# A change to a kernel

A Trainium2 kernel in raw Bass. Each change is traced through the code before it is run; then its result is given, and at the end why.

## The inputs

From the reference program:

~~~python
kernel_name = 'mk_adj_resnorm_d4_adj_r2_d38b7b'
~~~

The reference program's inputs, by name, type and shape:

~~~text
x: float32 [4096, 128]
adj: float32 [4096, 4096]
L0_gnn_W1: float32 [128, 128]
L0_gnn_b1: float32 [128]
L0_gnn_W2: float32 [128, 128]
L0_gnn_b2: float32 [128]
L1_gnn_Wq: float32 [128, 128]
L1_gnn_bq: float32 [128]
L1_gnn_Wk: float32 [128, 128]
L1_gnn_bk: float32 [128]
L1_gnn_Wv: float32 [128, 128]
L1_gnn_bv: float32 [128]
L1_gnn_Ws: float32 [128, 128]
L1_gnn_bs: float32 [128]
L1_gnn_Wb: float32 [384, 1]
L2_gnn_W: float32 [128, 128]
L2_gnn_b: float32 [128]
L3_gnn_d_list: float32 [3, 4096]
L3_gnn_weight: float32 [128, 128]
L3_gnn_filt: float32 [3, 4096]
L3_gnn_bias: float32 [128]
~~~

## The kernel

This version passes the check below. Parts that the changes do not touch are left out, as marked.

~~~python
from contextlib import ExitStack
import concourse.bass as bass
from concourse import mybir
from concourse.alu_op_type import AluOpType as ALU
ds = bass.ds
N, F, P = 4096, 128, 128
NB = N // P
CH = 512
BPC = CH // P
NCH = N // CH
TQ = 4
TC = NB // TQ
K_NEAR = 4
HEADS, C = 4, 32
JD = 3
LN_EPS = 1e-5
SPLIT = 64.0
MASKED = -1e30
# ... lines 19 to 28 stand in the diff
        self.eng, self.sem, self.base, self.turn, self.n = eng, sem, 0, None, 0
    def link(self, ins):
        self.n += 1
        ins.then_inc(self.sem, 1)
        self.eng.wait_ge(self.sem, self.value())
    def value(self):
        if self.turn is None:
            return self.base + self.n
        i, first, per_turn = self.turn
        return i * per_turn + (self.base + self.n - first * per_turn)
    def enter(self, i, first, per_turn):
        self.base, self.n, self.turn = self.base + self.n, 0, (i, first, per_turn)
# ... lines 41 to 44 left out
def graph_layers_kernel(nc, x, adj, W1, b1, W2, b2, Wq, bq, Wk, bk, Wv, bv, Ws, bs, Wb, Wh, bh,
# ... lines 46 to 48 left out
    X_AX = mybir.AxisListType.X
# ... lines 50 to 52 left out
    with ctx:
        def sb(name, shape, dt=f32):
            return ctx.enter_context(nc.sbuf_tensor(name, shape, dt))
        def sem(name):
            return ctx.enter_context(nc.semaphore(name))
        RES = TQ - 1
        xres = sb("xres", [P, NB * F])
# ... lines 60 to 62 left out
        adj_rows = sb("adj_rows", [P, N])
        maskb = sb("maskb", [P, 2, N], bf16)
        yT_sb = sb("yT_sb", [P, 2, CH])
        ident = sb("ident", [P, P])
# ... lines 67 to 69 left out
        wq4 = sb("wq4", [P, HEADS, 4, C])
        wk4 = sb("wk4", [P, HEADS, 4, C])
        bq4 = sb("bq4", [P, HEADS])
        bk4 = sb("bk4", [P, HEADS])
        bias_sb = sb("bias_sb", [P, 6, F])
        wb_sb = sb("wb_sb", [P, 3 * F])
# ... lines 76 to 105 left out
        gat = adj_rows[:, 0:2 * K_NEAR * F].rearrange("p (s n f) -> p s n f", s=2, n=K_NEAR)
        near_u = adj_rows[:, 2 * CH:4 * CH].rearrange("p (b f) -> p b f", f=F)
        e_tx = sb("e_tx", [P, 2 * CH])
        e_t, e_exp = e_tx[:, 0:CH], e_tx[:, CH:2 * CH]
        e_cq = sb("e_cq", [P, 2 * CH])
        e_c, e_q = e_cq[:, 0:CH], e_cq[:, CH:2 * CH]
# ... lines 112 to 114 left out
        oc = sb("oc", [P, 2, CH])
        xst = sb("xst", [P, 2, F])
        xTst = sb("xTst", [P, 2, P])
# ... lines 118 to 125 stand in the diff
        den4 = sb("den4", [P, HEADS])
        rden4 = sb("rden4", [P, HEADS])
        oTs = sb("oTs", [P, HEADS, P])
        cat = e_tx[:, 0:6 * F].rearrange("p (s n) -> p s n", s=2)
        cat_t = oc[:, 0, 0:3 * F]
        gate_z = sb("gate_z", [P, 1])
        gate_e = sb("gate_e", [P, 1])
        gate_b = sb("gate_b", [P, 1])
        att = sb("att", [P, F])
        xr_new = oc[:, 1, 0:F]
        o_sum = oc[:, 1, F:2 * F]
        st6 = sb("st6", [P, 6])
        mv = sb("mv", [P, 2])
        a_std = sb("a_std", [P, 1])
        a_rstd = sb("a_rstd", [P, 1])
        PS = ctx.enter_context(nc.psum_tensor("PS", [P, 8 * CH], f32))
        def bank(b):
            return PS[:, b * CH:(b + 1) * CH]
# ... lines 144 to 152 left out
        kst = R2[:, :].bitcast(f16).rearrange("p (h n) -> p h n", h=HEADS)
        key_rows = [tiles[:, 2, :], tiles[:, 3, :]]
        att_w = [tiles[:, h, :] for h in range(HEADS)]
        V = XA
        W_1, W_2, W_H, W_F, W_Q, W_K, W_V, W_S = (w_sb[:, i, :] for i in range(8))
        B_1, B_2, B_H, B_F, B_V, B_S = (bias_sb[:, i, :] for i in range(6))
# ... lines 159 to 164 left out
        def over_features(vec, n=BPC, f=F):
            return vec.unsqueeze(2).to_broadcast([P, n, f])
# ... lines 167 to 216 left out
        k_stacked = sem("k_stacked")
        mask_rows_in = sem("mask_rows_in")
        mask_ready = sem("mask_ready")
        xst_ready = sem("xst_ready")
        xT_turned = sem("xT_turned")
        xT_copied = sem("xT_copied")
        xr_ready = sem("xr_ready")
        xr_taken = sem("xr_taken")
        q_ready = sem("q_ready")
        q_halved = sem("q_halved")
        q_stacked = sem("q_stacked")
        s_ready = sem("s_ready")
        s_taken = sem("s_taken")
        max_ready = sem("max_ready")
        exp_done = sem("exp_done")
        pt_ready = sem("pt_ready")
        pt_by_act = sem("pt_by_act")
        pt_by_dve = sem("pt_by_dve")
        o_ready = sem("o_ready")
        o_copied = sem("o_copied")
        o_turned = sem("o_turned")
        gate_in = sem("gate_in")
        gate_exp = sem("gate_exp")
        avar_ready = sem("avar_ready")
        astd_ready = sem("astd_ready")
        att_done = sem("att_done")
        passed = sem("passed")
        act_link = sem("act_link")
# ... lines 245 to 264 left out
        def apart(eng):
            eng.sem_inc(passed, 1)
        block = ctx.enter_context(nc.Block())
        @block.sync
        def _(sp):
# ... lines 270 to 272 left out
            def load_rows(j, q):
                src = adj[ds(j * CH, CH), q * TC * P:(q + 1) * TC * P]
# ... lines 275 to 288 left out
            def load_tile(j, q):
                sp.dma_start(tiles16[:, q, :, :, :].rearrange("p a c n -> p (a c n)"),
                             adjT[ds((j * TQ + q) * P, P), :]).then_inc(tile_in[q], 16)
            def slot_free(k, j, q):
                if q < RES:
                    sp.wait_ge(tile_used[q], j + (loads_before(k, q) - (1 if is_kept(k, q) else 0)))
                else:
                    sp.wait_ge(y_ready, j + NCH * k)
# ... lines 297 to 302 left out
            sp.wait_ge(bank_turned, (NCH * TQ - 1) * TC)
            sp.wait_ge(rows_summed, NCH * TQ - 1)
            sp.wait_ge(adjT_out[0], 16)
            load_tile(0, 0)
            sp.wait_ge(bank_turned, NCH * TQ * TC)
            sp.wait_ge(rows_summed, NCH * TQ)
            sp.wait_ge(adjT_out[1], 16)
            load_tile(0, 1)
            for i in range(2):
                sp.wait_ge(adjT_out[i], 16 * NCH * TQ // 2)
                load_tile(0, 2 + i)
            load_rest(K_AGG1)
            for q in range(TQ):
                slot_free(K_AGG2, 0, q)
                if q >= 2:
                    sp.wait_ge(near_found, NB)
                load_tile(0, q)
            load_rest(K_AGG2)
            def load_mask_rows(b):
                sp.dma_start(adj_rows[:, :], adj[ds(b * P, P), :]).then_inc(mask_rows_in, 16)
            sp.wait_ge(att_done, 1)
            load_mask_rows(0)
            with sp.Fori(1, NB) as b:
                sp.wait_ge(mask_ready, b)
                apart(sp)
                load_mask_rows(b)
            def keep_tile(q):
                sp.dma_start(kept[q].rearrange("p a c n -> p (a c n)"), adjT[q * P:(q + 1) * P, :])\
# ... lines 331 to 337 stand in the diff
            for k in (K_HOP1, K_HOP2, K_FRM1, K_FRM2):
                slot_free(k, 0, RES)
                load_tile(0, RES)
                load_rest(k)
            for s in range(2):
                sp.wait_ge(out_stored[s], 16 * NCH // 2)
        @block.gpsimd
        def _(pool):
            pool.memset(ident[:, :], 0.0).then_inc(made, 1)
            pool.wait_ge(made, 1)
            pool.affine_select(out=ident[:, :], in_=ident[:, :], compare_op=ALU.not_equal, fill=1.0,
                               base=0, pattern=[[-1, P]], channel_multiplier=1).then_inc(made, 1)
            fills = [(eps_ln, LN_EPS), (zero1, 0.0), (neg_half, -0.5 * SPLIT ** 2), (ones3, 1.0)]
            fills += [(lo_q[C * r:C * (r + 1)], -1.0 if r >= 2 else 0.0) for r in range(4)]
            fills += [(lo_k[C * r:C * (r + 1)], -1.0 if r % 2 else 0.0) for r in range(4)]
# ... lines 353 to 356 left out
            def gather(b, s):
# ... lines 358 to 360 left out
                apart(pool)
# ... lines 362 to 371 left out
                    pool.wait_ge(u_ready, b - 1)
                    pool.wait_ge(rows_gathered[s], i * (16 * K_NEAR))
                    gather(b, s)
# ... lines 375 to 386 stand in the diff
            pe.wait_ge(fs_summed, 1)
            pe.transpose(PS[:, 0:NB], frm_t[:, 0, :], ident[0:NB, 0:NB]).then_inc(fs_turned, 1)
            pe.wait_ge(deg_ready, 1)
            def turn_tile(j, q, first):
                pe.wait_ge(rows_in[q % 2], j * 32 + 16 * (q // 2 + 1))
                for c in range(TC):
                    if not first:
                        pe.wait_ge(bank_split, j * (TQ * TC) + ((q - 1) * TC + c + 1))
                    for b in range(BPC):
                        src = tiles[:, q % 2, (b * TC + c) * P:(b * TC + c + 1) * P]
                        ins = pe.transpose(PS[:, c * CH + b * P:c * CH + (b + 1) * P], src, ident[:, :])
                    ins.then_inc(bank_turned, 1)
            def turn_chunk(j, first):
                for q in range(TQ):
                    turn_tile(j, q, first and q == 0)
# ... lines 402 to 405 left out
            def product(k):
                X = operand_of[k]
                first_c = NCH * k
                def quarter(j, s, q, head):
# ... lines 410 to 418 left out
                    for c in range(TC):
# ... lines 420 to 424 left out
                        ins = pe.matmul(bank(s), x_lo, t_hi, start=False,
                                        stop=(m == NB - 1 and k != K_AGG2), skip_group_check=True)
                    if q == RES:
                        if k != K_AGG2:
                            ins.then_inc(y_ready, 1)
# ... lines 430 to 480 left out
            def keys(b, first):
                z_hi, z_lo = (part[:, ds(b * P, P)] for part in zT)
                for g in range(NG):
                    if not first:
                        pe.wait_ge(keys_copied, b * NG + (g + 1 - NG))
                    for h in range(GRP // CH):
# ... lines 487 to 491 left out
                        ins = pe.matmul(PS[:, o:o + CH], ones3[:, :], sq3[:, o:o + CH], start=False,
                                        stop=True)
                    ins.then_inc(keys_ready, 1)
# ... lines 495 to 497 left out
            pe.wait_ge(keys_copied, NB * NG)
            product(K_AGG2)
            def kv_chunk(j, s, first):
                pe.wait_ge(kx_staged, j + 1)
                for b in range(BPC):
                    ins = pe.transpose(bank(4 + s)[:, b * P:(b + 1) * P], oc[:, s, b * P:(b + 1) * P],
                                       ident[:, :])
                ins.then_inc(kx_turned, 1)
# ... lines 506 to 508 left out
                for b in range(BPC):
                    ins = pe.matmul(bank(6 + s)[:, b * P:(b + 1) * P], yT_sb[:, s, b * P:(b + 1) * P],
                                    W_V, start=True, stop=True)
                ins.then_inc(v_ready, 1)
                for h in range(HEADS):
                    if not (first and s == 0):
                        pe.wait_ge(k_halved, j * HEADS + (h + 1 - HEADS))
                    pe.matmul(bank(h), wk4[:, h, :, :].rearrange("p r c -> p (r c)"), yT_sb[:, s, :],
                              start=True, stop=True).then_inc(k_ready, 1)
            pe.wait_ge(att_done, 1)
            kv_chunk(0, 0, True)
            kv_chunk(1, 1, True)
            with pe.Fori(1, NCH // 2) as i:
                kv_chunk(i * 2, 0, False)
# ... lines 523 to 615 stand in the diff
            with pe.Fori(1, NB // 2 - 1) as i:
                for s in range(2):
                    for h in range(HEADS):
                        phase(i * 2 + s, s, h, True, True, True)
# ... lines 620 to 626 stand in the diff
        @block.scalar
        def _(act):
            chain = Count(act, act_link)
            act.wait_ge(made, N_MADE)
            def store_tile(t, q):
                act.wait_ge(bank_split, t * TC + TC)
                act.dma_start(adjT[ds(t * P, P), :],
                              tiles16[:, 2 + q % 2, :, :, :].rearrange("p a c n -> p (a c n)"))\
                    .then_inc(adjT_out[q % 2], 16)
            def copy_tile(j, q, first, fresh):
                if not fresh:
                    act.wait_ge(adjT_out[q % 2], j * 32 + 16 * (q // 2))
                for c in range(TC):
                    act.wait_ge(bank_turned, j * (TQ * TC) + (q * TC + c + 1))
                    act.activation(tiles16[:, 2 + q % 2, 0, c, :], bank(c), ACT.Copy, scale=SPLIT)\
# ... lines 642 to 651 left out
            act.activation(deg[:, :], rowsum[:, :], ACT.Sqrt, bias=zero1[:, :]).then_inc(deg_root, 1)
            def product(k):
                first_c = NCH * k
                def chunk(j, s, n_ln, n_sw):
# ... lines 656 to 658 left out
                    if k == K_AGG1:
# ... lines 660 to 665 left out
                        act.sem_inc(zT_ready, 1)
# ... lines 667 to 670 left out
                    if k in (K_AGG2, K_HOP2, K_FRM2):
                        act.wait_ge(var_ready, j + (n_ln + 1))
                        act.activation(e_std[:, :], e_var[:, :], ACT.Sqrt, scale=1.0 / F,
                                       bias=eps_ln[:, :]).then_inc(std_ready, 1)
# ... lines 675 to 684 left out
            def keys(b, s, first):
                if not first:
                    act.wait_ge(near_found, b - 1)
                for g in range(NG):
                    act.wait_ge(keys_ready, b * NG + (g + 1))
                    act.activation(key_rows[s][:, g * GRP:(g + 1) * GRP], PS[:, g * GRP:(g + 1) * GRP],
                                   ACT.Copy).then_inc(keys_copied, 1)
# ... lines 692 to 699 left out
            act.activation(near_t[:, :], near_s[:, :], ACT.Sqrt, bias=zero1[:, :]).then_inc(s_near, 1)
# ... lines 701 to 704 left out
            act.activation(deg[:, :], rdeg2[:, :], ACT.Sqrt, bias=zero1[:, :]).then_inc(deg2_root, 1)
# ... lines 706 to 709 left out
            def kv_chunk(j, s, first):
                act.wait_ge(kx_turned, j + 1)
                if not first:
                    act.wait_ge(k_ready, j * HEADS - HEADS)
                act.activation(yT_sb[:, s, :], bank(4 + s), ACT.Copy).then_inc(kx_copied, 1)
                for h in range(HEADS):
                    r = h % 2
# ... lines 717 to 723 stand in the diff
                                   scale=SPLIT)\
                        .then_inc(k_halved, 1)
            khi = maskb[:, 0, 0:2 * CH].bitcast(f16).rearrange("p (r n) -> p r n", r=2)
            kv_chunk(0, 0, True)
            kv_chunk(1, 1, True)
# ... lines 729 to 744 stand in the diff
                    ins = act.activation(q_hi[:, hh, :], src, ACT.Identity, bias=bq4[:, h:h + 1],
                                   scale=SPLIT)
                ins.then_inc(q_halved, 1)
            def exponentials(v, s, h, i):
                if i == 0:
                    act.wait_ge(max_ready, v + 1)
                w = att_w[h][:, i * EXP:(i + 1) * EXP]
                act.activation(w, w, ACT.Exp, bias=nbias[:, h:h + 1], scale=ATT_SCALE / SPLIT ** 2,
# ... lines 753 to 762 stand in the diff
                act.activation(gate_e[:, :], gate_z[:, :], ACT.Exp, scale=-1.0, bias=zero1[:, :])\
                    .then_inc(gate_exp, 1)
            def root(b):
                act.wait_ge(avar_ready, b + 1)
                act.activation(a_std[:, :], mv[:, 1:2], ACT.Sqrt, bias=eps_ln[:, :]).then_inc(astd_ready, 1)
# ... lines 768 to 793 stand in the diff
                for h in range(HEADS):
                    phase(s, s, h, s > 0, True)
            with act.Fori(1, NB // 2 - 1) as i:
                for s in range(2):
                    for h in range(HEADS):
                        phase(i * 2 + s, s, h, True, True)
# ... lines 800 to 806 stand in the diff
                product(k)
        @block.vector
        def _(dve):
            chain = Count(dve, dve_link)
            link = chain.link
            dve.wait_ge(consts_in, N_CONSTS)
            dve.wait_ge(made, N_MADE)
            link(dve.tensor_tensor(frm_t[:, :, :], frm[:, 0, :, :], frm[:, 1, :, :], ALU.mult))
            link(dve.tensor_tensor(frm_t[:, :, :], frm_t[:, :, :], frm[:, 0, :, :], ALU.mult))
            link(dve.tensor_tensor(frm_t[:, 0, :], frm_t[:, 0, :], frm_t[:, 1, :], ALU.add))
            dve.tensor_tensor(frm_t[:, 0, :], frm_t[:, 0, :], frm_t[:, 2, :], ALU.add).then_inc(fs_summed, 1)
            for h in range(HEADS):
                for w4, w in ((wq4, W_Q), (wk4, W_K)):
                    link(dve.tensor_copy(w4[:, h, :, :], w[:, C * h:C * (h + 1)].unsqueeze(1)
# ... lines 821 to 824 left out
            dve.tensor_copy(fscale[:, :], PS[:, 0:NB]).then_inc(deg_ready, 1)
# ... lines 826 to 831 left out
            def sum_rows(j, q):
                dve.wait_ge(rows_in[q % 2], j * 32 + 16 * (q // 2 + 1))
                dve.tensor_reduce(rs_part[:, q, ds(j * BPC, BPC)],
                                  tiles[:, q % 2, :].rearrange("p (b m) -> p b m", b=BPC),
                                  X_AX, ALU.add).then_inc(rows_summed, 1)
# ... lines 837 to 845 left out
            def split(k, j, src):
                hi, lo = (part[:, ds(j * CH, CH)] for part in operand_of[k])
                link(dve.tensor_scalar(hi, src, SPLIT, None, ALU.mult))
                dve.scalar_tensor_tensor(lo, src, SPLIT, hi, ALU.mult, ALU.subtract).then_inc(x_ready[k], 1)
# ... lines 850 to 974 left out
            def search(b, s):
                dve.wait_ge(keys_copied, b * NG + NG)
# ... lines 977 to 991 left out
            dve.tensor_scalar(near_s[:, :], near_s[:, :], 0.0, 1e-10, ALU.max, ALU.add).then_inc(d_near, 1)
            dve.wait_ge(s_near, 2)
            link(dve.tensor_reduce(rdeg2[:, :], ns, X_AX, ALU.add))
            dve.tensor_tensor(rdeg2[:, :], rdeg2[:, :], rowsum[:, :], ALU.add).then_inc(deg2_ready, 1)
            link(dve.tensor_scalar(near_s[:, :], near_s[:, :], SPLIT ** 2, None, ALU.mult))
            dve.wait_ge(deg2_root, 1)
            link(dve.reciprocal(rdeg2[:, :], deg[:, :]))
            scale_x(K_AGG2, rdeg2)
            product(K_AGG2)
            khi = maskb[:, 0, 0:2 * CH].bitcast(f16).rearrange("p (r n) -> p r n", r=2)
            def stage_chunk(j, s):
                dve.tensor_copy(oc[:, s, :], xres[:, ds(j * CH, CH)]).then_inc(kx_staged, 1)
            def kv_chunk(j, s, nxt):
                if nxt:
# ... lines 1006 to 1008 left out
                dve.tensor_tensor(by_block(V[:, ds(j * CH, CH)]), by_block(bank(6 + s)), over_blocks(B_V),
                                  ALU.add).then_inc(v_taken, 1)
# ... lines 1011 to 1017 stand in the diff
                kv_chunk(i * 2, 0, True)
                kv_chunk(i * 2 + 1, 1, True)
# ... lines 1020 to 1039 stand in the diff
            def stack_queries(b, s, pr):
# ... lines 1041 to 1129 stand in the diff
            chain.leave(NB // 2 - 2)
# ... lines 1131 to 1139 stand in the diff
            for k in (K_HOP1, K_HOP2, K_FRM1, K_FRM2):
                product(k)
_INS = ['x', 'adj', 'L0_gnn_W1', 'L0_gnn_b1', 'L0_gnn_W2', 'L0_gnn_b2', 'L1_gnn_Wq', 'L1_gnn_bq',
# ... lines 1143 to 1163 left out
~~~

## The check

Each version is built for the chip and then run in the instruction-level simulator with its race detector on. The run must end, and the outputs must be finite and agree with the reference within bounds. A version can fail by a data race, a semaphore race, a deadlock, NaN or inf, wrong values, a read of memory that it has not written, or a refusal by the build. The simulator fills memory that was never written with NaN and refuses most reads of bytes that still belong to an earlier tile. The race detector takes semaphore waits and drains, with what follows from them, as order. Queue order serves between TensorE's matmuls and transposes, except in the row-tile case below; on another engine it does not order a compute instruction's write after an earlier compute instruction's read, whatever the distance. It also counts as data races, when nothing orders them, two engines on one PSUM bank and 32-partition quadrant, reads included; two matmuls from different row tiles of one tiling mode into one bank and quadrant; and two Pool instructions in which different Q7 cores both read or both write the same 16 partitions, the cores being counted from each operand's start partition. A wait on an engine's compute instruction covers its earlier compute instructions. Most reads of SBUF or PSUM bytes last written under another tensor's name are refused, padding included.

## Change 1, to the kernel above

~~~diff
--- before.py
+++ after.py
@@ -19,10 +19,13 @@
 ATT_SCALE = 1.0 / float(C) ** 0.5
 GRP = 1024
 NG = N // GRP
-EXP = 2048
+EXP = 1024
 STEPS = NB // 4
-ACT_STEPS = [0, 1, 3, 4, 6, 7]
-DVE_STEPS = [t for t in range(STEPS) if t not in ACT_STEPS]
+DVE_STEPS = [1, 4, 6]
+ACT_STEPS = [t for t in range(STEPS) if t not in DVE_STEPS]
+S_RING = 2
+T_RING = 4
+LAG = 3
 K_AGG1, K_AGG2, K_HOP1, K_HOP2, K_FRM1, K_FRM2 = range(6)
 class Count:
     def __init__(self, eng, sem):
@@ -118,8 +121,8 @@
         q_full = sb("q_full", [P, 2, P])
         q_hi = sb("q_hi", [P, 2, P], f16)
         qst = sb("qst", [P, 2, HEADS, P], f16)
-        pts = e_cq[:, :].rearrange("p (s n) -> p s n", s=2)
-        mx_part = sb("mx_part", [P, NG])
+        pts = [e_c, e_q, yT_sb[:, 0, :], yT_sb[:, 1, :]]
+        mx_part = sb("mx_part", [P, STEPS])
         mx4 = sb("mx4", [P, 2, HEADS])
         nbias = sb("nbias", [P, HEADS])
         den = sb("den", [P, 2, HEADS, N // EXP])
@@ -331,7 +334,7 @@
                     .then_inc(kept_in[q], 16)
             sp.wait_ge(mask_ready, NB)
             keep_tile(0)
-            sp.wait_ge(s_ready, NB * HEADS * NG)
+            sp.wait_ge(s_ready, NB * HEADS * STEPS)
             keep_tile(1)
             keep_tile(2)
             sp.wait_ge(pt_ready, NB * HEADS * STEPS)
@@ -375,12 +378,20 @@
             pool.wait_ge(k_stacked, NCH * HEADS)
             def stage_x(b, s):
                 pool.tensor_copy(xst[:, s, :], xres[:, ds(b * F, F)]).then_inc(xst_ready, 1)
-            stage_x(0, 0)
-            stage_x(1, 1)
+            def mask(b, s):
+                pool.wait_ge(mask_rows_in, b * 16 + 16)
+                pool.tensor_scalar(maskb[:, s, :], adj_rows[:, :], 0.0, MASKED, ALU.is_equal, ALU.mult)\
+                    .then_inc(mask_ready, 1)
+            for s in range(2):
+                stage_x(s, s)
+            mask(1, 1)
             with pool.Fori(1, NB // 2) as i:
                 for s in range(2):
-                    pool.wait_ge(xT_turned, i * 2 + (s - 1))
-                    stage_x(i * 2 + s, s)
+                    b = i * 2 + s
+                    pool.wait_ge(xT_turned, b - 1)
+                    stage_x(b, s)
+                    pool.wait_ge(s_taken, (b - 1) * (HEADS * STEPS))
+                    mask(b, s)
         @block.tensor
         def _(pe):
             pe.wait_ge(made, N_MADE)
@@ -523,93 +534,94 @@
                 kv_chunk(i * 2 + 1, 1, False)
             pe.wait_ge(k_stacked, NCH * HEADS)
             pe.wait_ge(v_taken, NCH)
-            OUT = 6 * CH
-            MISC = 7 * CH
-            def turn_x(b, s, prev):
+            def turn_x(b, s, m):
                 pe.wait_ge(xst_ready, b + 1)
-                if prev:
-                    pe.wait_ge(gate_in, b - 2)
-                pe.transpose(PS[:, MISC:MISC + P], xst[:, s, :], ident[:, :]).then_inc(xT_turned, 1)
-            def queries(b, s, pr):
+                pe.transpose(bank(m)[:, 0:P], xst[:, s, :], ident[:, :]).then_inc(xT_turned, 1)
+            def queries(b, s, pr, m):
                 if pr == 0:
                     pe.wait_ge(xT_copied, b + 1)
-                    pe.matmul(PS[:, MISC:MISC + F], xTst[:, s, :], W_S, start=True,
+                    pe.matmul(bank(m)[:, 0:F], xTst[:, s, :], W_S, start=True,
                               stop=True).then_inc(xr_ready, 1)
                 else:
                     pe.wait_ge(xr_taken, b + 1)
+                    pe.wait_ge(q_halved, b * 2 + 1)
                 for hh in range(2):
-                    o = MISC + P + hh * P
-                    ins = pe.matmul(PS[:, o:o + P], wq4[:, 2 * pr + hh, :, :].rearrange("p r c -> p (r c)"),
+                    o = P + hh * P
+                    ins = pe.matmul(bank(m)[:, o:o + P],
+                                    wq4[:, 2 * pr + hh, :, :].rearrange("p r c -> p (r c)"),
                                     xTst[:, s, :], start=True, stop=True)
                 ins.then_inc(q_ready, 1)
-            def scores(v, qb, s, h, i, first):
-                if i == 0 and h % 2 == 0:
+            def scores(v, qb, s, h, t, first):
+                if t == 0 and h % 2 == 0:
                     pe.wait_ge(q_stacked, qb * 2 + (h // 2 + 1))
-                if not (first and i < 2):
-                    pe.wait_ge(s_taken, v * NG + (i - 1))
-                for n in range(GRP // CH):
-                    o = i * GRP + n * CH
-                    p_o = (i % 2) * GRP + n * CH
-                    ins = pe.matmul(PS[:, p_o:p_o + CH], qst[:, s, h, :], kst[:, h, o:o + CH],
-                                    start=True, stop=True)
-                ins.then_inc(s_ready, 1)
+                if not (first and t < S_RING):
+                    pe.wait_ge(s_taken, v * STEPS + (t - S_RING + 1))
+                pe.matmul(bank(t % S_RING), qst[:, s, h, :], kst[:, h, t * CH:(t + 1) * CH],
+                          start=True, stop=True).then_inc(s_ready, 1)
             def turn_weights(v, h, t):
-                if t % (STEPS * EXP // N) == 0:
-                    pe.wait_ge(exp_done, v * (N // EXP) + (t * 4 * P // EXP + 1))
+                if t % (EXP // CH) == 0:
+                    pe.wait_ge(exp_done, v * (N // EXP) + (t // (EXP // CH) + 1))
                 for r in range(4):
                     col = (4 * t + r) * P
-                    o = (4 + t % 2) * CH + r * P
-                    ins = pe.transpose(PS[:, o:o + P], att_w[h][:, col:col + P], ident[:, :])
+                    ins = pe.transpose(bank(S_RING + t % T_RING)[:, r * P:(r + 1) * P],
+                                       att_w[h][:, col:col + P], ident[:, :])
                 ins.then_inc(pt_ready, 1)
-            def weigh_values(b, v, h, t, prev):
+            def weigh_values(b, s, v, h, t, prev, prevprev):
                 if t in ACT_STEPS:
                     pe.wait_ge(pt_by_act, v * len(ACT_STEPS) + (ACT_STEPS.index(t) + 1))
                 else:
                     pe.wait_ge(pt_by_dve, v * len(DVE_STEPS) + (DVE_STEPS.index(t) + 1))
                 if t == 0 and h == 0 and prev:
-                    pe.wait_ge(o_copied, b)
+                    if prevprev:
+                        pe.wait_ge(gate_in, b - 1)
+                    else:
+                        pe.wait_ge(q_halved, 4)
                 for r in range(4):
                     m = 4 * t + r
-                    ins = pe.matmul(PS[C * r:C * (r + 1), OUT + h * P:OUT + (h + 1) * P],
+                    ins = pe.matmul(bank(6 + s)[C * r:C * (r + 1), h * P:(h + 1) * P],
                                     V[:, m * F + C * h:m * F + C * (h + 1)],
-                                    pts[:, t % 2, r * P:(r + 1) * P], start=(t == 0),
+                                    pts[t % T_RING][:, r * P:(r + 1) * P], start=(t == 0),
                                     stop=(t == STEPS - 1), skip_group_check=True,
                                     tile_position=(0, C * r))
                 if t == STEPS - 1 and h == HEADS - 1:
                     ins.then_inc(o_ready, 1)
-            def turn_out(b, s, asked):
+            def turn_out(b, m, asked):
                 pe.wait_ge(o_copied, b + 1)
                 if asked:
                     pe.wait_ge(q_halved, b * 2 + 6)
                 for h in range(HEADS):
-                    ins = pe.transpose(PS[:, MISC + h * P:MISC + (h + 1) * P], oTs[:, h, :], ident[:, :])
+                    ins = pe.transpose(bank(m)[:, h * P:(h + 1) * P], oTs[:, h, :], ident[:, :])
                 ins.then_inc(o_turned, 1)
             def phase(b, s, h, prev, prevprev, nxt):
                 v = b * HEADS + h
                 for t in range(STEPS):
+                    if t >= LAG:
+                        weigh_values(b, s, v, h, t - LAG, prev, prevprev)
+                    elif h > 0:
+                        weigh_values(b, s, v - 1, h - 1, STEPS + t - LAG, prev, prevprev)
+                    elif prev:
+                        weigh_values(b - 1, 1 - s, v - 1, HEADS - 1, STEPS + t - LAG, True, True)
                     turn_weights(v, h, t)
-                    if t > 0:
-                        weigh_values(b, v, h, t - 1, prev)
-                    if t % 2 == 0 and (h < 2 or nxt):
+                    if h < 2 or nxt:
                         scores(v + 2, b if h < 2 else b + 1, s if h < 2 else 1 - s, (h + 2) % HEADS,
-                               t // 2, False)
-                    if h == 0 and nxt:
-                        if t == 0:
-                            turn_x(b + 1, 1 - s, prevprev)
-                        if t == 4:
-                            queries(b + 1, 1 - s, 0)
-                    if h == 1:
-                        if t == 0 and nxt:
-                            queries(b + 1, 1 - s, 1)
-                        if t == 5 and prev:
-                            turn_out(b - 1, 1 - s, nxt)
-                weigh_values(b, v, h, STEPS - 1, prev)
-            turn_x(0, 0, False)
-            queries(0, 0, 0)
-            queries(0, 0, 1)
+                               t, False)
+                    if nxt and h == 0 and t == 5:
+                        if prev:
+                            pe.wait_ge(o_copied, b)
+                        else:
+                            pe.wait_ge(xr_taken, 1)
+                            pe.wait_ge(q_halved, 2)
+                        turn_x(b + 1, 1 - s, 7 - s)
+                    if nxt and h == 1 and t % 4 == 0:
+                        queries(b + 1, 1 - s, t // 4, 7 - s)
+                    if prev and h == 2 and t == 0:
+                        turn_out(b - 1, 7 - s, nxt)
+            turn_x(0, 0, 7)
+            queries(0, 0, 0, 7)
+            queries(0, 0, 1, 7)
             for v in range(2):
-                for i in range(NG):
-                    scores(v, 0, 0, v, i, v == 0)
+                for t in range(STEPS):
+                    scores(v, 0, 0, v, t, v == 0)
             for s in range(2):
                 for h in range(HEADS):
                     phase(s, s, h, s > 0, False, True)
@@ -620,7 +632,9 @@
             for s in range(2):
                 for h in range(HEADS):
                     phase(NB - 2 + s, s, h, True, True, s == 0)
-            turn_out(NB - 1, 1, False)
+            for t in range(STEPS - LAG, STEPS):
+                weigh_values(NB - 1, 1, NB * HEADS - 1, HEADS - 1, t, True, True)
+            turn_out(NB - 1, 7, False)
             pe.wait_ge(att_done, NB + 1)
             for k in (K_HOP1, K_HOP2, K_FRM1, K_FRM2):
                 product(k)
@@ -717,7 +731,7 @@
                     act.wait_ge(k_ready, j * HEADS + (h + 1))
                     if not (first and s == 0 and h < 2):
                         act.wait_ge(k_stacked, j * HEADS + (h - 1))
-                    act.activation(pts[:, r, :], bank(h), ACT.Identity, bias=bk4[:, h:h + 1],
+                    act.activation(pts[r], bank(h), ACT.Identity, bias=bk4[:, h:h + 1],
                                    scale=SPLIT)\
                         .then_inc(act_link, 1)
                     act.activation(khi[:, r, :], bank(h), ACT.Identity, bias=bk4[:, h:h + 1],
@@ -729,16 +743,16 @@
             with act.Fori(1, NCH // 2) as i:
                 kv_chunk(i * 2, 0, False)
                 kv_chunk(i * 2 + 1, 1, False)
-            def copy_xT(b, s):
+            def copy_xT(b, s, m):
                 act.wait_ge(xT_turned, b + 1)
-                act.activation(xTst[:, s, :], PS[:, 7 * CH:7 * CH + P], ACT.Copy).then_inc(xT_copied, 1)
-            def halve_queries(b, s, pr, first):
+                act.activation(xTst[:, s, :], bank(m)[:, 0:P], ACT.Copy).then_inc(xT_copied, 1)
+            def halve_queries(b, s, pr, m, first):
                 act.wait_ge(q_ready, b * 2 + (pr + 1))
                 if not (first and pr == 0):
                     act.wait_ge(q_stacked, b * 2 + pr)
                 for hh in range(2):
                     h = 2 * pr + hh
-                    src = PS[:, 7 * CH + P + hh * P:7 * CH + P + (hh + 1) * P]
+                    src = bank(m)[:, P + hh * P:P + (hh + 1) * P]
                     act.activation(q_full[:, hh, :], src, ACT.Identity, bias=bq4[:, h:h + 1],
                                    scale=SPLIT)\
                         .then_inc(act_link, 1)
@@ -753,10 +767,10 @@
                                accum_out=den[:, s, h, i:i + 1]).then_inc(exp_done, 1)
             def copy_turned(v, t):
                 act.wait_ge(pt_ready, v * STEPS + (t + 1))
-                act.activation(pts[:, t % 2, :], bank(4 + t % 2), ACT.Copy).then_inc(pt_by_act, 1)
-            def copy_out(b, s):
+                act.activation(pts[t % T_RING], bank(S_RING + t % T_RING), ACT.Copy).then_inc(pt_by_act, 1)
+            def copy_out(b, m):
                 act.wait_ge(o_ready, b + 1)
-                act.activation(oTs[:, :, :].rearrange("p r n -> p (r n)"), bank(6), ACT.Copy)\
+                act.activation(oTs[:, :, :].rearrange("p r n -> p (r n)"), bank(m), ACT.Copy)\
                     .then_inc(o_copied, 1)
             def gate(b):
                 act.wait_ge(gate_in, b + 1)
@@ -768,26 +782,23 @@
             def phase(b, s, h, prev, nxt):
                 v = b * HEADS + h
                 for t in range(STEPS):
+                    if prev and h == 0 and t == LAG:
+                        copy_out(b - 1, 7 - s)
                     if t in ACT_STEPS:
                         copy_turned(v, t)
-                    if h == 0:
-                        if t == 0 and prev:
-                            copy_out(b - 1, 1 - s)
-                        if t == 1 and nxt:
-                            copy_xT(b + 1, 1 - s)
-                        if t == 6 and nxt:
-                            halve_queries(b + 1, 1 - s, 0, False)
-                    if h == 1 and t == 1 and nxt:
-                        halve_queries(b + 1, 1 - s, 1, False)
-                    if h == 2 and t == 4 and prev:
+                    if nxt and h == 0 and t == 6:
+                        copy_xT(b + 1, 1 - s, 7 - s)
+                    if nxt and h == 1 and t % 4 == 2:
+                        halve_queries(b + 1, 1 - s, t // 4, 7 - s, False)
+                    if prev and h == 3 and t == 0:
                         gate(b - 1)
-                    if h == 3 and t == 4 and prev:
+                    if prev and h == 3 and t == 6:
                         root(b - 1)
-                    if t in (1, 4) and (h < HEADS - 1 or nxt):
-                        exponentials(v + 1, s if h < HEADS - 1 else 1 - s, (h + 1) % HEADS, t // 4)
-            copy_xT(0, 0)
-            halve_queries(0, 0, 0, True)
-            halve_queries(0, 0, 1, True)
+                    if t % 2 == 1 and (h < HEADS - 1 or nxt):
+                        exponentials(v + 1, s if h < HEADS - 1 else 1 - s, (h + 1) % HEADS, t // 2)
+            copy_xT(0, 0, 7)
+            halve_queries(0, 0, 0, 7, True)
+            halve_queries(0, 0, 1, 7, True)
             for i in range(N // EXP):
                 exponentials(0, 0, 0, i)
             for s in range(2):
@@ -800,7 +811,7 @@
             for s in range(2):
                 for h in range(HEADS):
                     phase(NB - 2 + s, s, h, True, s == 0)
-            copy_out(NB - 1, 1)
+            copy_out(NB - 1, 7)
             gate(NB - 1)
             root(NB - 1)
             for k in (K_HOP1, K_HOP2, K_FRM1, K_FRM2):
@@ -1011,7 +1022,7 @@
                 for h in range(HEADS):
                     dve.wait_ge(k_halved, j * HEADS + (h + 1))
                     dve.scalar_tensor_tensor(kst[:, h, ds(j * CH, CH)], khi[:, h % 2, :], lo_k[:, :],
-                                             pts[:, h % 2, :], ALU.mult, ALU.add).then_inc(k_stacked, 1)
+                                             pts[h % 2], ALU.mult, ALU.add).then_inc(k_stacked, 1)
             stage_chunk(0, 0)
             stage_chunk(1, 1)
             with dve.Fori(0, NCH // 2 - 1) as i:
@@ -1020,20 +1031,15 @@
             kv_chunk(NCH - 2, 0, False)
             kv_chunk(NCH - 1, 1, False)
             dve.wait_ge(k_stacked, NCH * HEADS)
-            def mask(b, s):
-                dve.wait_ge(mask_rows_in, b * 16 + 16)
-                dve.tensor_scalar(maskb[:, s, :], adj_rows[:, :], 0.0, MASKED, ALU.is_equal, ALU.mult)\
-                    .then_inc(mask_ready, 1)
-            def take_scores(v, s, h, i):
-                dve.wait_ge(s_ready, v * NG + (i + 1))
+            def take_scores(v, s, h, t):
+                dve.wait_ge(s_ready, v * STEPS + (t + 1))
                 apart(dve)
-                o = (i % 2) * GRP
                 dve.tensor_tensor_reduce(
-                    out=att_w[h][:, i * GRP:(i + 1) * GRP], in0=PS[:, o:o + GRP],
-                    in1=maskb[:, s, i * GRP:(i + 1) * GRP], scale=1.0, scalar=-3.0e38, op0=ALU.add,
-                    op1=ALU.max, accum_out=mx_part[:, i:i + 1]).then_inc(s_taken, 1)
-                if i == NG - 1:
-                    dve.wait_ge(s_taken, v * NG + (i + 1))
+                    out=att_w[h][:, t * CH:(t + 1) * CH], in0=bank(t % S_RING),
+                    in1=maskb[:, s, t * CH:(t + 1) * CH], scale=1.0, scalar=-3.0e38, op0=ALU.add,
+                    op1=ALU.max, accum_out=mx_part[:, t:t + 1]).then_inc(s_taken, 1)
+                if t == STEPS - 1:
+                    dve.wait_ge(s_taken, v * STEPS + (t + 1))
                     link(dve.tensor_reduce(mx4[:, s, h:h + 1], mx_part[:, :], X_AX, ALU.max))
                     dve.tensor_scalar(nbias[:, h:h + 1], mx4[:, s, h:h + 1], -ATT_SCALE / SPLIT ** 2, None,
                                       ALU.mult).then_inc(max_ready, 1)
@@ -1041,89 +1047,108 @@
                 dve.wait_ge(q_halved, b * 2 + (pr + 1))
                 dve.scalar_tensor_tensor(qst[:, s, 2 * pr:2 * pr + 2, :], q_hi[:, :, :], lo_q[:, :],
                                          q_full[:, :, :], ALU.mult, ALU.add).then_inc(q_stacked, 1)
-            def take_xr(b, s):
+            def take_xr(b, m):
                 dve.wait_ge(xr_ready, b + 1)
-                dve.tensor_tensor(xr_new[:, :], PS[:, 7 * CH:7 * CH + F], B_S, ALU.add)\
-                    .then_inc(xr_taken, 1)
+                dve.tensor_tensor(xr_new[:, :], bank(m)[:, 0:F], B_S, ALU.add).then_inc(xr_taken, 1)
             def keep_xr(b, s):
                 dve.wait_ge(xr_taken, b + 1)
                 link(dve.tensor_copy(cat[:, s, F:2 * F], xr_new[:, :]))
             def copy_turned(v, t):
                 dve.wait_ge(pt_ready, v * STEPS + (t + 1))
-                dve.tensor_copy(pts[:, t % 2, :], bank(4 + t % 2)).then_inc(pt_by_dve, 1)
-            def normalise(b, s):
-                dve.wait_ge(o_turned, b + 1)
-                link(dve.tensor_reduce(den4[:, :], den[:, s, :, :], X_AX, ALU.add))
-                link(dve.reciprocal(rden4[:, :], den4[:, :]))
-                link(dve.scalar_tensor_tensor(rden4[:, :], mx4[:, s, :], MASKED / 10, rden4[:, :],
-                                              ALU.is_gt, ALU.mult))
-                link(dve.tensor_reduce(o_sum[:, :].rearrange("p (h c) -> p h c", h=HEADS),
-                                       bank(7).rearrange("p (h r c) -> p h c r", h=HEADS, r=4),
-                                       X_AX, ALU.add))
-                link(dve.tensor_tensor(cat[:, s, 0:F].rearrange("p (c h) -> p h c", h=HEADS),
-                                       o_sum[:, :].rearrange("p (h c) -> p h c", h=HEADS),
-                                       over_features(rden4[:, :], HEADS, C), ALU.mult))
-                link(dve.tensor_tensor(cat[:, s, 2 * F:3 * F], cat[:, s, 0:F], cat[:, s, F:2 * F],
-                                       ALU.subtract))
-                link(dve.tensor_tensor_reduce(out=cat_t[:, :], in0=cat[:, s, :], in1=wb_sb[:, :], scale=1.0,
-                                              scalar=0.0, op0=ALU.mult, op1=ALU.add,
-                                              accum_out=gate_z[:, :]))
-                dve.sem_inc(gate_in, 1)
-            def blend(b, s):
-                dve.wait_ge(gate_exp, b + 1)
-                link(dve.tensor_scalar(gate_b[:, :], gate_e[:, :], 1.0, None, ALU.add))
-                link(dve.reciprocal(gate_b[:, :], gate_b[:, :]))
-                link(dve.tensor_scalar(gate_b[:, :], gate_b[:, :], -1.0, None, ALU.mult))
-                link(dve.scalar_tensor_tensor(att[:, :], cat[:, s, 2 * F:3 * F], gate_b[:, :],
-                                              cat[:, s, 0:F], ALU.mult, ALU.add))
-                link(dve.tensor_tensor(att[:, :], att[:, :], xres[:, ds(b * F, F)], ALU.add))
-                link(dve.bn_stats(st6[:, :], att[:, :]))
-                apart(dve)
-                link(dve.bn_aggr(mv[:, :], st6[:, :]))
-                dve.sem_inc(avar_ready, 1)
-            def finish(b, s):
-                dve.wait_ge(astd_ready, b + 1)
-                link(dve.reciprocal(a_rstd[:, :], a_std[:, :]))
-                dve.tensor_scalar(xres[:, ds(b * F, F)], att[:, :], mv[:, 0:1], a_rstd[:, :], ALU.subtract,
-                                  ALU.mult).then_inc(att_done, 1)
+                dve.tensor_copy(pts[t % T_RING], bank(S_RING + t % T_RING)).then_inc(pt_by_dve, 1)
+            def weigh_heads(b, s, part):
+                if part == 0:
+                    dve.wait_ge(exp_done, b * (HEADS * N // EXP) + (HEADS * N // EXP))
+                    link(dve.tensor_reduce(den4[:, :], den[:, s, :, :], X_AX, ALU.add))
+                elif part == 1:
+                    link(dve.reciprocal(rden4[:, :], den4[:, :]))
+                else:
+                    link(dve.scalar_tensor_tensor(rden4[:, :], mx4[:, s, :], MASKED / 10, rden4[:, :],
+                                                  ALU.is_gt, ALU.mult))
+            def normalise(b, s, m, part):
+                if part == 0:
+                    dve.wait_ge(o_turned, b + 1)
+                    link(dve.tensor_reduce(o_sum[:, :].rearrange("p (h c) -> p h c", h=HEADS),
+                                           bank(m).rearrange("p (h r c) -> p h c r", h=HEADS, r=4),
+                                           X_AX, ALU.add))
+                elif part == 1:
+                    link(dve.tensor_tensor(cat[:, s, 0:F].rearrange("p (c h) -> p h c", h=HEADS),
+                                           o_sum[:, :].rearrange("p (h c) -> p h c", h=HEADS),
+                                           over_features(rden4[:, :], HEADS, C), ALU.mult))
+                elif part == 2:
+                    link(dve.tensor_tensor(cat[:, s, 2 * F:3 * F], cat[:, s, 0:F], cat[:, s, F:2 * F],
+                                           ALU.subtract))
+                else:
+                    link(dve.tensor_tensor_reduce(out=cat_t[:, :], in0=cat[:, s, :], in1=wb_sb[:, :],
+                                                  scale=1.0, scalar=0.0, op0=ALU.mult, op1=ALU.add,
+                                                  accum_out=gate_z[:, :]))
+                    dve.sem_inc(gate_in, 1)
+            def blend(b, s, part):
+                if part == 0:
+                    dve.wait_ge(gate_exp, b + 1)
+                    link(dve.tensor_scalar(gate_b[:, :], gate_e[:, :], -1.0, -1.0, ALU.mult, ALU.add))
+                elif part == 1:
+                    link(dve.reciprocal(gate_b[:, :], gate_b[:, :]))
+                elif part == 2:
+                    link(dve.scalar_tensor_tensor(att[:, :], cat[:, s, 2 * F:3 * F], gate_b[:, :],
+                                                  cat[:, s, 0:F], ALU.mult, ALU.add))
+                elif part == 3:
+                    link(dve.tensor_tensor(att[:, :], att[:, :], xres[:, ds(b * F, F)], ALU.add))
+                elif part == 4:
+                    link(dve.bn_stats(st6[:, :], att[:, :]))
+                else:
+                    apart(dve)
+                    link(dve.bn_aggr(mv[:, :], st6[:, :]))
+                    dve.sem_inc(avar_ready, 1)
+            def finish(b, part):
+                if part == 0:
+                    dve.wait_ge(astd_ready, b + 1)
+                    link(dve.reciprocal(a_rstd[:, :], a_std[:, :]))
+                else:
+                    dve.tensor_scalar(xres[:, ds(b * F, F)], att[:, :], mv[:, 0:1], a_rstd[:, :],
+                                      ALU.subtract, ALU.mult).then_inc(att_done, 1)
             def phase(b, s, h, prev, nxt):
                 v = b * HEADS + h
                 for t in range(STEPS):
-                    if t % 2 == 0 and (h < 2 or nxt):
+                    if t in DVE_STEPS:
+                        copy_turned(v, t)
+                    if h < 2 or nxt:
                         if h == 2 and t == 0:
                             dve.wait_ge(mask_ready, b + 2)
-                        take_scores(v + 2, s if h < 2 else 1 - s, (h + 2) % HEADS, t // 2)
-                    if t in DVE_STEPS:
-                        copy_turned(v, t)
-                    if h == 1 and t == 3 and nxt:
-                        stack_queries(b + 1, 1 - s, 1)
-                if h == 0 and nxt:
-                    stack_queries(b + 1, 1 - s, 0)
-                    take_xr(b + 1, 1 - s)
-                    mask(b + 1, 1 - s)
-                if h == 1:
-                    if prev:
-                        normalise(b - 1, 1 - s)
-                    if nxt:
+                        take_scores(v + 2, s if h < 2 else 1 - s, (h + 2) % HEADS, t)
+                    if h == 0 and prev and t < 3:
+                        weigh_heads(b - 1, 1 - s, t)
+                    if h == 1 and nxt:
+                        if t == 1:
+                            take_xr(b + 1, 7 - s)
+                        if t in (4, 7):
+                            stack_queries(b + 1, 1 - s, t // 5)
+                    if h == 2 and prev and 2 <= t < 6:
+                        normalise(b - 1, 1 - s, 7 - s, t - 2)
+                    if h == 3 and prev:
+                        if 1 <= t < 7:
+                            blend(b - 1, 1 - s, t - 1)
+                    if h == 3 and nxt and t == 6:
                         keep_xr(b + 1, 1 - s)
-                if h == 2 and prev:
-                    blend(b - 1, 1 - s)
-                if h == 3 and prev:
-                    finish(b - 1, 1 - s)
-            mask(0, 0)
+                    if h == 3 and prev and t == 7:
+                        finish(b - 1, 0)
+                        finish(b - 1, 1)
+            dve.wait_ge(mask_rows_in, 16)
+            dve.tensor_scalar(maskb[:, 0, :], adj_rows[:, :], 0.0, MASKED, ALU.is_equal, ALU.mult)\
+                .then_inc(mask_ready, 1)
             stack_queries(0, 0, 0)
-            take_xr(0, 0)
+            take_xr(0, 7)
             stack_queries(0, 0, 1)
             keep_xr(0, 0)
             dve.wait_ge(mask_ready, 1)
             for v in range(2):
-                for i in range(NG):
-                    take_scores(v, 0, v, i)
+                for t in range(STEPS):
+                    take_scores(v, 0, v, t)
             for s in range(2):
                 for h in range(HEADS):
                     phase(s, s, h, s > 0, True)
             with dve.Fori(1, NB // 2 - 1) as i:
-                chain.enter(i, 1, 2 * (4 + 7 + 7 + 1 + 1))
+                chain.enter(i, 1, 2 * (4 + 3 + 4 + 6 + 1 + 1))
                 for s in range(2):
                     for h in range(HEADS):
                         phase(i * 2 + s, s, h, True, True)
@@ -1131,9 +1156,14 @@
             for s in range(2):
                 for h in range(HEADS):
                     phase(NB - 2 + s, s, h, True, s == 0)
-            normalise(NB - 1, 1)
-            blend(NB - 1, 1)
-            finish(NB - 1, 1)
+            for part in range(3):
+                weigh_heads(NB - 1, 1, part)
+            for part in range(4):
+                normalise(NB - 1, 1, 7, part)
+            for part in range(6):
+                blend(NB - 1, 1, part)
+            for part in range(2):
+                finish(NB - 1, part)
             dve.wait_ge(att_done, NB + 1)
             for j in range(NCH):
                 split(K_HOP1, j, xres[:, j * CH:(j + 1) * CH])
~~~

### Trace

1. Hunks in order.
- Constants: EXP 1024, DVE_STEPS [1,4,6], ACT_STEPS [0,2,3,5,7], S_RING 2, T_RING 4, LAG 3.
- `pts` becomes e_c, e_q, yT_sb[:,0], yT_sb[:,1]; `mx_part` has 8 columns; `den` has 4 per head.
- SP: the `s_ready` total uses STEPS.
- Pool: `mask` moves here for b≥1.
- PE: scores in banks 0-1, weight transposes in banks 2-5, output and misc share banks 6/7 by s; `weigh_values` lags 3 steps.
- ACT: bank argument m, new step positions, four exponentials per head.
- DVE: 512-wide `take_scores`, epilogue cut into parts, `chain.enter` count, mask 0 inline.

2. Link count per block: take_scores 4, weigh_heads 3, normalise 4, blend 6, keep_xr 1, finish 1, total 19. This equals `4 + 3 + 4 + 6 + 1 + 1`. `s_ready` reaches 32·4·8 = 1024, the value SP waits for. In `weigh_heads`, `HEADS * N // EXP` is 16, so the wait is 16(b+1).

3. Pool `mask`. Operands are SBUF only, start at partition 0, and each core keeps its own partitions. Whether Pool accepts `is_equal`/`mult` with a bf16 output, the Trainium skill does not say.
- `mask(1,1)` waits `mask_rows_in`≥32, which SP sends after `mask_ready`≥1 from DVE, so increments come in order.
- `mask(2,0)` overwrites maskb[:,0] after `s_taken`≥32, which covers all reads of block 0 (v 0-3).
- SP reloads `adj_rows` after `mask_ready`≥b.
- Liveness for b=2: `s_taken` 32 arrives in phase(0,h=1); mask 2 is needed at phase(1,h=2) via `mask_ready, b + 2` = 3.
- At b=31 the wait is 33 only under `nxt`, which is false there, so it is skipped.

4. Transpose ring, banks 2-5 and `pts`. `turn_weights(v,t)` overwrites the bank that the copy of step t-4 read. `weigh_values` of step t-3 comes just before it, and that of step t-4 one step earlier, with its wait on `pt_by_act` or `pt_by_dve`. The copy of step t overwrites pts[t%4], read by the matmuls of step t-4, which precede the transposes behind `pt_ready`. The Trainium skill, page "PSUM — Partial Sum Buffer", states that matmuls complete in program order. At v=0, yT_sb and banks 2-5 were last used in kv_chunk, covered by `k_stacked` and `v_taken`.

5. Scores. At v=2,t=0 PE waits `s_taken`≥15 for bank 0 (v=1,t=6); at v=1,t=0 it waits 7. Does `take_scores(v+2)` overwrite att_w before head v-2's transposes read it? Those precede the scores matmul on PE, and the `s_ready` wait covers them. `mx_part` reuse follows a linked reduce. `nbias[h]` is rewritten at v+4, after transposes of v that waited for `exp_done`.

6. Banks 6/7, with block 0 output in bank 6 and block 1 in bank 7.
- Prologue, bank 7: the W_S matmul follows `xT_copied`. ACT `halve_queries(0,0)` and DVE `take_xr(0)` share the bank, and DVE's `stack_queries(0,0,0)` waits `q_halved`≥1 first. PE's pr=1 waits `xr_taken`≥1 and `q_halved`≥1, so ACT's second read comes after DVE's.
- phase(0,h=0,t=5): `turn_x(1)` into bank 7 waits `xr_taken` 1 and `q_halved` 2.
- b=1: output into bank 7 waits `q_halved`≥4. `take_xr(1)` is covered because queries pr=1 waited `xr_taken`≥2.
- b=1,t=5: `turn_x(2)` into bank 6 waits `o_copied`≥1. `turn_out(0)` into bank 6 waits `q_halved`≥6.
- b=2: output into bank 6 waits `gate_in`≥1, after normalise(0) read it.
- Tail: `turn_out(31,7)` waits `o_copied`≥32.

7. Steady state, phase(0,h=1), bank 7. Can ACT and DVE read it together? PE at t=0 issues the W_S matmul (`xr_ready`=2), then two query matmuls (`q_ready`=3), all in bank 7.
- DVE at t=1 runs `take_xr(1,7)` with its own wait `xr_ready`≥2 only. That increment sits on the W_S matmul, before the query matmuls into the same bank and all quadrants.
- DVE's earlier waits can cover those matmuls. The PE order at t=0 is weigh, turn_weights, scores(t=0), queries. At t=1 it is weigh, turn, scores(t=1).
- DVE at t=1 first runs `copy_turned` (`pt_ready` for t=1) and `take_scores` (`s_ready` for t=1), both later on PE than the queries. The PE-against-DVE pair is ordered.

8. ACT against DVE on the same bank. ACT at h=1,t=2 runs `halve_queries(1,1,0,7,False)`, reading bank(7)[:,128:384].
- Its waits are `q_ready`≥3 and `q_stacked`≥2 (the prologue stack). Neither follows `take_xr(1)`.
- Just before, `copy_turned(1,2)` waits `pt_ready` for v=1,t=2. PE's waits before that transpose: `pt_by_act` for v=0,t=7; `s_taken`≥`3*8+0`=24 at scores(3,t=1), which is DVE's last take of phase h=0; `pt_by_dve` for v=0,t=6; `exp_done`; and `xT_copied`. scores(3,t=2), with `s_taken`≥25, is issued after turn_weights(t=2). All these DVE events precede `take_xr`.
- ACT's t=1 `exponentials(2,…,0)` waits `max_ready`≥3, from DVE's phase h=0,t=7, also earlier.
- The other direction: does DVE's `take_xr` at t=1 follow `q_halved`≥3? That wait stands in `stack_queries` at t=4, later. PE events up to scores(t=1) depend on no ACT instruction of step t=2.
- The old order ran `stack_queries(b + 1, 1 - s, 0)` directly before `take_xr`, and its `q_halved` wait separated the two reads. That pairing is removed here.
- DVE reads columns 0:128 and ACT reads 128:384 of bank 7, both over 128 partitions, with no order either way. The same skill page states that two engines reading disjoint columns of one bank and quadrant collide. The check counts this as a data race.

9. Could a hang come first? In phase(0,h=0), PE turn(t) needs `exp_done` for t//2+1 from the ACT prologue, which needs `max_ready`≥1 from the DVE prologue. `turn_x(1)` at t=5 feeds ACT at t=6. In h=1, turn(t=6) needs the fourth exponential of v=1, issued at ACT h=0,t=7. Nothing circular appears before step 8's point.

10. Remaining places.
- `xr_new` is written at h=1,t=1 and kept at h=3,t=6, after blend parts 2 and earlier have read cat; the slot F:2F was last read by linked normalise parts.
- `cat_t` is oc[:,0] and `o_sum` is a different range of oc[:,1].
- The gate becomes 1/(-e-1), equal to the old -1/(1+e).
- `den[s]` is read at h=0 under the `exp_done` wait, and rewritten at h=3 behind `max_ready`.
- `qst` for block b+1, pr=0, is stacked at h=1,t=4, ahead of PE's wait at h=2,t=0.

11. Weighing. Counts, rings, mask handoff and output banks close on quoted waits. The unordered pair in step 8, `take_xr(b+1)` on DVE against `halve_queries(b+1, pr=0)` on ACT in bank 7-s, lacks an order on every schedule and arises first at block 0, head 1. A build refusal of the Pool `tensor_scalar` would come earlier but is only possible. The forecast is a data race as a PSUM bank conflict.

Verdict before the run: it fails with a data race (chance of passing: 6 in 100).

### Result

The version failed with a data race.

~~~text
PsumBankConflict: PSUM bank conflict (core 0): Activation READ(PS) and the earlier DVE READ(PS) both use PSUM bank 7, partitions 0-31, and nothing orders them: the earlier instruction is DVE instruction #915 and engine Activation is only synchronized with DVE instructions through #909.
Prior Instruction I-9497 : DVE TensorTensor wait:S[xr_ready]>=2 out=[dt.float32@oc_set+512:[[1024, 128], [1, 128]]] in=[dt.float32@PS_set+3584:[[4096, 128], [1, 128]], dt.float32@bias_sb_set+640:[[768, 128], [1, 128]]] op=AluOpType.add  update:S[xr_taken]++1
Current Instruction I-7438 : ACT Activation wait:S[q_stacked]>=2 out=[dt.float32@q_full_set:[[256, 128], [1, 128]]] in=[dt.float32@PS_set+3712:[[4096, 128], [1, 128]], dt.float32@bq4_set:[[4, 128], [1, 1]], 64, 0] func=ActivationFunctionType.Identity  update:S[act_link]++1
~~~

## Trying a fix

Step 8 found it: DVE #915, waiting `xr_ready`>=2, is `take_xr(1,7)`; the Activation with `q_stacked`>=2 is `halve_queries(1,1,0,7,False)`. ACT is synchronized only through DVE #909. It needs `xr_taken`; the prologue must be exempt, since DVE waits `q_halved` there first.

~~~diff
--- before.py
+++ after.py
@@ -749,4 +749,6 @@
             def halve_queries(b, s, pr, m, first):
                 act.wait_ge(q_ready, b * 2 + (pr + 1))
+                if pr == 0 and not first:
+                    act.wait_ge(xr_taken, b + 1)
                 if not (first and pr == 0):
                     act.wait_ge(q_stacked, b * 2 + pr)
~~~

ACT's first-half read now follows `take_xr` of the same block; the second half already follows it through PE's wait. DVE reaches `take_xr` at t=1 on PE work of steps 0 and 1, which needs no ACT instruction from t=2 on, so no cycle appears. The prologue keeps its order. Link counts and space stay unchanged. A hidden fault in left-out lines or in values remains the main risk. Chance of passing: 84 in 100.

The patched version passed the check.

The pass confirms that `act.wait_ge(xr_taken, b + 1)` orders the pair and deadlocks nothing in the check; the patched version was not run on a chip. It cures the fault and gives up the possible overlap of ACT's first-half read with `take_xr`, nothing of the change. The cause says the prologue "must be exempt": that holds only while `stack_queries(0, 0, 0)` stands before `take_xr(0, 7)`. The printed lines show no other place to mend.

## Why change 1 failed

The rule comes from the check, and the Trainium skill, page "PSUM — Partial Sum Buffer", agrees: two engines on one bank and quadrant collide, reads and disjoint columns included.

Before the change, the `q_halved` wait of the neighbouring `stack_queries` put DVE's read after ACT's. The change moved that call to t=4. The patched version orders the reads the other way round, DVE first.

On a chip, an overlap of the two reads would raise `PSUM_COLLISION` and mostly return wrong data, by that page; whether they overlap in time was not run.

The trace in hindsight. Step 8 decided it, naming the pair, the bank, the waits and the removed `stack_queries` pairing; steps 7 and 8 hold on recount. The results settle step 3's doubt: the build accepts the Pool `tensor_scalar`. Step 4's claim on the last use of yT_sb and banks 2-5 rested partly on left-out lines. The trace named no second fault, and the patched version showed none.

To carry over. When a change moves a step that touches PSUM to another position in a software pipeline, list every read and write of each shared bank and 32-partition quadrant, and find what orders each pair of accesses by different engines, disjoint columns and read against read included. Check in particular whether the old order came from a neighbouring call's wait that has now moved.
